# A change to a kernel

A Trainium2 kernel in Tile for eight cores. Each change is traced through the code before it is run; then its result is given, and at the end why.

## The inputs

From the reference program:

~~~python
kernel_name = 'mk_hybrid_d1_jaxref_r4_208a9e'
~~~

The reference program's inputs, by name, type and shape, before any split over the cores:

~~~text
L0_attn_a_x: bfloat16 [4, 2048, 256]
L0_attn_a_w_qkv: bfloat16 [256, 768]
L0_attn_a_w_proj: bfloat16 [256, 256]
L0_attn_a_b_proj: bfloat16 [256]
L0_attn_b_Wq: bfloat16 [256, 256]
L0_attn_b_Wk: bfloat16 [256, 256]
L0_attn_b_Wv: bfloat16 [256, 256]
L0_attn_b_Wo: bfloat16 [256, 256]
L0_ffn_CB: bfloat16 [256, 256]
L0_ffn_SCB: bfloat16 [256]
L0_ffn_bias: bfloat16 [256]
~~~

## The kernel

This version passes the check below.

~~~python
import numpy as np
import ml_dtypes
import concourse.bass as bass
import concourse.tile as tile
from concourse import mybir
BF = mybir.dt.bfloat16
F32 = mybir.dt.float32
HF = mybir.dt.float16
AF = mybir.ActivationFunctionType
ALU = mybir.AluOpType
AX = mybir.AxisListType
EPS = 1e-5
ALPHA = 16 * 0.0175
BETA = 16 * 36.75
GROUPS = [list(range(8))]
L_MIN, L_MAX = 1e-30, 1e34
RERUN_ABOVE = 0
def input_shard_spec():
    return {}
def _consts():
    eps = float(np.finfo(np.float32).eps)
    idx = np.arange(2048, dtype=np.float32)
    scale = (1.0 / (10000.0 ** (np.arange(0, 16, 2, dtype=np.float32) / 16) + eps)).astype(np.float32)
    ang = idx[:, None] * scale[None, :]
    pos = np.stack([np.sin(ang), np.cos(ang)], axis=-1).reshape(2048, 16)
    pq = np.zeros((2, 128, 2048), np.float32)
    for g in range(4):
        pq[:, 32 * g:32 * g + 16, :] = pos.T[None]
        pq[0, 32 * g + 16, 128:] = -BETA
        pq[1, 32 * g + 16, :] = 1.0
    sel = np.zeros((128, 128), np.float32)
    for g in range(4):
        sel[32 * g:32 * g + 16, 32 * g + 16] = -ALPHA
    cm = np.zeros((128, 4, 128), np.float32)
    cm[:, 0] = np.eye(128)
    cm[:, 1] = sel
    q, k = np.arange(128)[:, None], np.arange(128)[None, :]
    cm[:, 2] = np.where(k <= q, 0.0, -1e30)
    cm[:, 3] = np.where(q > k, -60000.0, 0.0)
    kk, qq = np.arange(128)[:, None], np.arange(64)[None, :]
    band = ((kk - qq >= 0) & (kk - qq <= 64)).astype(np.float32)
    vm = np.ones((2, 128, 4), np.float32)
    vm[0, :32, 0] = 0.0
    vm[1, 96:, 1] = 0.0
    eo = (np.arange(128) // 16) % 2
    vm[:, :, 2] = 1 - eo
    vm[:, :, 3] = eo
    b = ml_dtypes.bfloat16
    return pq.astype(b), cm.astype(b), band.astype(b), vm, pos.astype(b)
def _exact_consts():
    q, j = np.arange(128)[:, None], np.arange(192)[None, :]
    am = np.zeros((16, 128, 192), np.float32)
    for n in range(16):
        t = n * 128 - 32 + j
        am[n] = np.where((j - q >= 0) & (j - q <= 64) & (t >= 0) & (t < 2048), 0.0, -1e30)
    cmk = np.where(np.arange(3968)[None, :] <= np.arange(128)[:, None] + 1920, 0.0, -1e30).astype(np.float32)
    hm = (np.arange(128)[:, None] // 16 == np.arange(8)[None, :]).astype(np.float32)
    b = ml_dtypes.bfloat16
    return am.astype(b), cmk.astype(b), hm, np.eye(128).astype(np.float16)
def _exact_path(tc, ins, out, pos_tok):
    nc = tc.nc
    am_np, cmk_np, hm_np, id_np = _exact_consts()
    am_d = nc.inline_tensor(am_np, name="x_am")
    cmk_d = nc.inline_tensor(cmk_np, name="x_cmk")
    hm_d = nc.inline_tensor(hm_np, name="x_hm")
    id_d = nc.inline_tensor(id_np, name="x_id")
    pos_d = nc.inline_tensor(pos_tok, name="x_pos")
    x = ins["L0_attn_a_x"].rearrange("b t n -> (b t) n")
    PADDED = 2112
    qa_d = nc.dram_tensor("x_qa", [8192, 256], HF)
    ka_d = nc.dram_tensor("x_ka", [4 * PADDED, 256], HF)
    va_d = nc.dram_tensor("x_va", [4 * PADDED, 256], HF)
    x2_d = nc.dram_tensor("x_x2", [8192, 256], F32)
    qb_d = nc.dram_tensor("x_qb", [8192, 256], HF)
    kb_d = nc.dram_tensor("x_kb", [8192, 256], HF)
    vb_d = nc.dram_tensor("x_vb", [8192, 256], HF)
    from contextlib import ExitStack
    with ExitStack() as ctx:
        ep = lambda **k: ctx.enter_context(tc.tile_pool(**k))
        cst = ep(name="xcst", bufs=1)
        wk = ep(name="xwk", bufs=1)
        pb = ep(name="xpb", bufs=1, space=bass.MemoryType.PSUM)
        pt = ep(name="xpt", bufs=2, space=bass.MemoryType.PSUM)
        idh_t = cst.tile([128, 128], HF, name="x_idh")
        nc.sync.dma_start(out=idh_t[:], in_=id_d[:, :])
        idh = idh_t[:]
        hm = cst.tile([128, 8], F32, name="x_hmt")
        nc.sync.dma_start(out=hm[:], in_=hm_d[:, :])
        cmk = cst.tile([128, 3968], BF, name="x_cmkt")
        nc.sync.dma_start(out=cmk[:], in_=cmk_d[:, :])
        wqkv = cst.tile([128, 2, 768], BF, name="x_wqkv")
        nc.sync.dma_start(out=wqkv[:], in_=ins["L0_attn_a_w_qkv"].rearrange("(t p) n -> p t n", p=128))
        wb = cst.tile([128, 2, 768], BF, name="x_wb")
        for i, nm in enumerate(["L0_attn_b_Wq", "L0_attn_b_Wk", "L0_attn_b_Wv"]):
            nc.sync.dma_start(out=wb[:, :, 256 * i:256 * i + 256], in_=ins[nm].rearrange("(t p) n -> p t n", p=128))
        wp = cst.tile([128, 2, 256], BF, name="x_wp")
        nc.sync.dma_start(out=wp[:], in_=ins["L0_attn_a_w_proj"].rearrange("(t p) n -> p t n", p=128))
        wo = cst.tile([128, 2, 256], BF, name="x_wo")
        nc.sync.dma_start(out=wo[:], in_=ins["L0_attn_b_Wo"].rearrange("(t p) n -> p t n", p=128))
        brow = cst.tile([128, 2, 256], BF, name="x_brow")
        nc.sync.dma_start(out=brow[:, 0, :], in_=ins["L0_attn_a_b_proj"].rearrange("(o n) -> o n", o=1).to_broadcast([128, 256]))
        nc.sync.dma_start(out=brow[:, 1, :], in_=ins["L0_ffn_bias"].rearrange("(o n) -> o n", o=1).to_broadcast([128, 256]))
        cb = cst.tile([128, 2, 256], BF, name="x_cb")
        nc.sync.dma_start(out=cb[:], in_=ins["L0_ffn_CB"].rearrange("(t p) n -> p t n", p=128))
        scb = cst.tile([128, 2], BF, name="x_scb")
        nc.sync.dma_start(out=scb[:], in_=ins["L0_ffn_SCB"].rearrange("(t p) -> p t", p=128))
        scbf = cst.tile([128, 2], F32, name="x_scbf")
        nc.vector.tensor_scalar_mul(scbf[:], scb[:], 1.0 / 127.0)
        cbs = cst.tile([128, 2, 256], HF, name="x_cbs")
        for t in range(2):
            nc.vector.tensor_scalar_mul(cbs[:, t, :], cb[:, t, :], scbf[:, t:t + 1])
        eps_t = cst.tile([128, 1], F32, name="x_eps")
        nc.vector.memset(eps_t[:], EPS)
        zero = cst.tile([32, 256], HF, name="x_zero")
        nc.vector.memset(zero[:], 0.0)
        for d in (ka_d, va_d):
            for b in range(4):
                nc.sync.dma_start(out=d[b * PADDED:b * PADDED + 32, :], in_=zero[:])
                nc.sync.dma_start(out=d[b * PADDED + 2080:b * PADDED + 2112, :], in_=zero[:])
        def transposed(src, name, rows=(128,)):
            n = sum(rows)
            dst = wk.tile([128, 2, n], HF, name=name)
            ps = pt.tile([128, 2, 512], HF, name="x_pt")
            o = 0
            for s, r in zip(src, rows):
                for kt in range(2):
                    nc.tensor.transpose(ps[:, kt, o:o + r], s[:, kt * 128:(kt + 1) * 128], idh[0:r, 0:r])
                o += r
            nc.vector.tensor_copy(out=dst[:], in_=ps[:, :, 0:n])
            return dst
        cbt = cst.tile([128, 2, 256], HF, name="x_cbt")
        ps = pt.tile([128, 2, 2, 128], HF, name="x_pt")
        for kt in range(2):
            for nt in range(2):
                nc.tensor.transpose(ps[:, kt, nt, :], cbs[:, nt, kt * 128:(kt + 1) * 128], idh)
        nc.vector.tensor_copy(out=cbt[:], in_=ps[:].rearrange("p a b n -> p a (b n)"))
        def layernorm(src, name):
            st = wk.tile([128, 6], F32, name="x_st")
            mv = wk.tile([128, 2], F32, name="x_mv")
            rs = wk.tile([128, 1], F32, name="x_rs")
            yn = wk.tile([128, 256], HF, name=name)
            nc.vector.bn_stats(out=st[:], in_=src)
            nc.vector.bn_aggr(out=mv[:], in_=st[:])
            nc.scalar.activation(rs[:], mv[:, 1:2], AF.Ln, bias=eps_t[:])
            nc.scalar.activation(rs[:], rs[:], AF.Exp, scale=-0.5)
            nc.vector.tensor_scalar(yn[:], src, mv[:, 0:1], rs[:], op0=ALU.subtract, op1=ALU.mult)
            return yn
        def project(yT, w, n, c0=0):
            ps = pt.tile([128, n], F32, name="x_pt")
            for t in range(2):
                nc.tensor.matmul(ps[:], yT[:, t, 0:128], w[:, t, c0:c0 + n], start=t == 0, stop=t == 1)
            return ps
        def ffn(dst, src):
            yn = layernorm(src, "x_ynf")
            yT = transposed([yn[:]], "x_yTf")
            ps = project(yT, cbt, 256)
            tmp = wk.tile([128, 256], F32, name="x_ff")
            nc.vector.tensor_add(tmp[:], src, brow[:, 1, :])
            nc.vector.tensor_add(dst, tmp[:], ps[:])
        def softmax_pv(S, mask, K, scale, v_of, on, head):
            sm = wk.tile([128, K], F32, name="x_sm")
            nc.vector.tensor_add(sm[:], S, mask)
            m = wk.tile([128, 1], F32, name="x_m")
            nc.vector.tensor_reduce(m[:], sm[:], axis=AX.X, op=ALU.max)
            nm = wk.tile([128, 1], F32, name="x_nm")
            nc.vector.tensor_scalar_mul(nm[:], m[:], -scale)
            P = wk.tile([128, K], HF, name="x_P")
            l = wk.tile([128, 1], F32, name="x_l")
            nc.scalar.activation(P[:], sm[:], AF.Exp, bias=nm[:], scale=scale)
            nc.vector.tensor_reduce(l[:], P[:], axis=AX.X, op=ALU.add)
            r = wk.tile([128, 1], F32, name="x_r")
            nc.vector.reciprocal(r[:], l[:])
            nb = (K + 127) // 128
            PT = wk.tile([128, nb, 128], HF, name="x_PT")
            for b0 in range(0, nb, 4):
                ps = pt.tile([128, 4, 128], HF, name="x_pt")
                for i in range(b0, min(b0 + 4, nb)):
                    rows = min(128, K - 128 * i)
                    nc.tensor.transpose(ps[0:rows, i - b0, :], P[:, 128 * i:128 * i + rows], idh)
                    nc.vector.tensor_copy(out=PT[0:rows, i, :], in_=ps[0:rows, i - b0, :])
            po = pt.tile([128, 16], F32, name="x_pt")
            for i in range(nb):
                v, rows = v_of(i)
                nc.tensor.matmul(po[:], PT[0:rows, i, :], v, start=i == 0, stop=i == nb - 1)
            nc.vector.tensor_scalar_mul(on[:, 16 * head:16 * head + 16], po[:], r[:])
        with tc.For_i(0, 4, 1) as b:
            with tc.For_i(0, 16, 1) as n:
                xt = wk.tile([128, 256], BF, name="x_xt")
                nc.sync.dma_start(out=xt[:], in_=x[bass.ds(b * 2048 + n * 128, 128), :])
                yT = transposed([layernorm(xt[:], "x_yn")[:]], "x_yT")
                qkv = wk.tile([128, 768], HF, name="x_qkv")
                for c0, w in ((0, 512), (512, 256)):
                    ps = project(yT, wqkv, w, c0)
                    nc.vector.tensor_copy(out=qkv[:, c0:c0 + w], in_=ps[:])
                nc.sync.dma_start(out=qa_d[bass.ds(b * 2048 + n * 128, 128), :], in_=qkv[:, 0:256])
                nc.sync.dma_start(out=ka_d[bass.ds(b * PADDED + n * 128 + 32, 128), :], in_=qkv[:, 256:512])
                nc.sync.dma_start(out=va_d[bass.ds(b * PADDED + n * 128 + 32, 128), :], in_=qkv[:, 512:768])
        with tc.For_i(0, 4, 1) as b:
            with tc.For_i(0, 16, 1) as n:
                row = b * 2048 + n * 128
                prow = b * PADDED + n * 128
                q = wk.tile([128, 256], HF, name="x_q")
                k = wk.tile([128, 2, 256], HF, name="x_k")
                v = wk.tile([128, 2, 256], HF, name="x_v")
                xt = wk.tile([128, 256], BF, name="x_xt2")
                am = wk.tile([128, 192], BF, name="x_amt")
                pos = wk.tile([128, 16], BF, name="x_post")
                nc.sync.dma_start(out=q[:], in_=qa_d[bass.ds(row, 128), :])
                for d, t in ((ka_d, k), (va_d, v)):
                    nc.sync.dma_start(out=t[:, 0, :], in_=d[bass.ds(prow, 128), :])
                    nc.sync.dma_start(out=t[0:64, 1, :], in_=d[bass.ds(prow + 128, 64), :])
                nc.sync.dma_start(out=xt[:], in_=x[bass.ds(row, 128), :])
                nc.sync.dma_start(out=am[:], in_=am_d[bass.ds(n, 1), :, :].rearrange("o p n -> p (o n)"))
                nc.sync.dma_start(out=pos[:], in_=pos_d[bass.ds(n * 128, 128), :])
                qT = transposed([q[:]], "x_qT")
                kT = transposed([k[:, 0], k[0:64, 1]], "x_kT", (128, 64))
                on = wk.tile([128, 256], HF, name="x_on")
                for h in range(16):
                    qm = wk.tile([128, 128], HF, name="x_qm")
                    nc.vector.tensor_scalar_mul(qm[:], qT[:, h // 8, :], hm[:, h % 8:h % 8 + 1])
                    S = pb.tile([128, 2048], F32, name="x_S")
                    nc.tensor.matmul(S[:, 0:192], qm[:], kT[:, h // 8, :], start=True, stop=True)
                    softmax_pv(S[:, 0:192], am[:], 192, 0.25,
                               lambda i: (v[0:128 - 64 * i, i, 16 * h:16 * h + 16], 128 - 64 * i), on, h)
                ps = project(transposed([on[:]], "x_oT"), wp, 256)
                x1 = wk.tile([128, 256], F32, name="x_x1")
                nc.vector.tensor_add(x1[:], xt[:], brow[:, 0, :])
                nc.vector.tensor_add(x1[:], x1[:], ps[:])
                x2 = wk.tile([128, 256], F32, name="x_x2t")
                ffn(x2[:], x1[:])
                nc.sync.dma_start(out=x2_d[bass.ds(row, 128), :], in_=x2[:])
                yT = transposed([layernorm(x2[:], "x_yn3")[:]], "x_yT3")
                for i, d in enumerate((qb_d, kb_d, vb_d)):
                    ps = project(yT, wb, 256, 256 * i)
                    o = wk.tile([128, 256], HF, name=f"x_o{i}")
                    if i < 2:
                        nc.vector.tensor_add(o[:].rearrange("p (h d) -> p h d", d=16), ps[:].rearrange("p (h d) -> p h d", d=16),
                                             pos[:].unsqueeze(1).to_broadcast([128, 16, 16]))
                    else:
                        nc.vector.tensor_copy(out=o[:], in_=ps[:])
                    nc.sync.dma_start(out=d[bass.ds(row, 128), :], in_=o[:])
        outf = out.rearrange("b t n -> (b t) n")
        with tc.For_i(0, 4, 1) as b:
            kT = cst.tile([128, 2, 2048], HF, name="x_kTb")
            v = cst.tile([128, 16, 256], HF, name="x_vb_t")
            ks = cst.tile([128, 16, 256], HF, name="x_ks")
            nc.sync.dma_start(out=v[:], in_=vb_d[bass.ds(b * 2048, 2048), :].rearrange("(i p) n -> p i n", p=128))
            nc.sync.dma_start(out=ks[:], in_=kb_d[bass.ds(b * 2048, 2048), :].rearrange("(i p) n -> p i n", p=128))
            for i in range(16):
                t = transposed([ks[:, i, :]], "x_kt1")
                nc.vector.tensor_copy(out=kT[:, :, 128 * i:128 * i + 128], in_=t[:])
            with tc.For_i(0, 16, 1) as n:
                row = b * 2048 + n * 128
                q = wk.tile([128, 256], HF, name="x_qb2")
                x2 = wk.tile([128, 256], F32, name="x_x2b")
                nc.sync.dma_start(out=q[:], in_=qb_d[bass.ds(row, 128), :])
                nc.sync.dma_start(out=x2[:], in_=x2_d[bass.ds(row, 128), :])
                qT = transposed([q[:]], "x_qTb")
                mask = wk.tile([128, 2048], BF, name="x_cmask")
                nc.vector.tensor_copy(out=mask[:], in_=cmk[:, bass.ds(1920 - n * 128, 2048)])
                on = wk.tile([128, 256], HF, name="x_onb")
                for h in range(16):
                    qm = wk.tile([128, 128], HF, name="x_qmb")
                    nc.vector.tensor_scalar_mul(qm[:], qT[:, h // 8, :], hm[:, h % 8:h % 8 + 1])
                    S = pb.tile([128, 2048], F32, name="x_S")
                    for j in range(4):
                        nc.tensor.matmul(S[:, 512 * j:512 * j + 512], qm[:], kT[:, h // 8, 512 * j:512 * j + 512], start=True, stop=True)
                    softmax_pv(S[:], mask[:], 2048, 1.0 / 16, lambda i: (v[:, i, 16 * h:16 * h + 16], 128), on, h)
                ps = project(transposed([on[:]], "x_oTb"), wo, 256)
                x3 = wk.tile([128, 256], F32, name="x_x3")
                nc.vector.tensor_add(x3[:], x2[:], ps[:])
                ot = wk.tile([128, 256], BF, name="x_out")
                ffn(ot[:], x3[:])
                nc.sync.dma_start(out=outf[bass.ds(row, 128), :], in_=ot[:])
def kernel(tc: tile.TileContext, ins: dict, outs: list) -> None:
    nc = tc.nc
    out = outs[0]
    pq_np, cm_np, band_np, vm_np, pos_tok = _consts()
    pq_d = nc.inline_tensor(pq_np, name="c_pos")
    cm_d = nc.inline_tensor(cm_np, name="c_mats")
    band_d = nc.inline_tensor(band_np, name="c_band")
    vm_d = nc.inline_tensor(vm_np, name="c_vm")
    x = ins["L0_attn_a_x"].rearrange("b t n -> (b t) n")
    pid = nc.partition_id()
    par = pid % 2
    x0 = (pid // 2) * 2048
    from contextlib import ExitStack
    with ExitStack() as ctx:
        ep = lambda **k: ctx.enter_context(tc.tile_pool(**k))
        cst = ep(name="cst", bufs=1)
        wk = ep(name="wk", bufs=2)
        xin = ep(name="xin", bufs=2)
        wk3 = ep(name="wk3", bufs=4)
        pp = ep(name="pp", bufs=8)
        pa_pool = ep(name="pa_pool", bufs=4)
        w1 = ep(name="w1", bufs=1)
        psS = ep(name="psS", bufs=2, space=bass.MemoryType.PSUM)
        psO = ep(name="psO", bufs=1, space=bass.MemoryType.PSUM)
        psA = ep(name="psA", bufs=1, space=bass.MemoryType.PSUM)
        psM = ep(name="psM", bufs=2, space=bass.MemoryType.PSUM)
        nc.scalar.preload_act_table_set("natural_log_exp_and_others")
        xh, xo = [], []
        def load_x(c, eng):
            h = xin.tile([128, 3, 256], BF, name="xh")
            o = xin.tile([128, 2, 256], BF, name="xo")
            T0 = x0 + par * 256 + 512 * c
            if c == 0:
                eng.dma_start(out=h[0:32, 0, :], in_=x[bass.ds(x0 + par * 224, 32), :])
                eng.dma_start(out=h[32:128, 0, :], in_=x[bass.ds(x0 + par * 256, 96), :])
            else:
                eng.dma_start(out=h[:, 0, :], in_=x[bass.ds(x0 + par * 256 + (512 * c - 32), 128), :])
            eng.dma_start(out=h[:, 1, :], in_=x[bass.ds(x0 + par * 256 + (512 * c + 96), 128), :])
            if c == 3:
                eng.dma_start(out=h[0:32, 2, :], in_=x[bass.ds(x0 + par * 256 + (512 * c + 224), 32), :])
                eng.dma_start(out=h[32:64, 2, :], in_=x[bass.ds(x0 + 1792, 32), :])
            else:
                eng.dma_start(out=h[0:64, 2, :], in_=x[bass.ds(x0 + par * 256 + (512 * c + 224), 64), :])
            eng.dma_start(out=o[:], in_=x[bass.ds(T0, 256), :].rearrange("(i p) n -> p i n", p=128))
            xh.append(h)
            xo.append(o)
        cm = cst.tile([128, 4, 128], BF, name="cm")
        nc.scalar.dma_start(out=cm[:], in_=cm_d[:, :, :])
        wqkv = cst.tile([128, 2, 768], BF, name="wqkv")
        nc.scalar.dma_start(out=wqkv[:], in_=ins["L0_attn_a_w_qkv"].rearrange("(t p) n -> p t n", p=128))
        load_x(0, nc.sync)
        vm = cst.tile([128, 4], F32, name="vm")
        nc.scalar.dma_start(out=vm[:], in_=vm_d[bass.ds(par, 1), :, :].rearrange("o p n -> p (o n)"))
        band = cst.tile([128, 64], BF, name="band")
        nc.sync.dma_start(out=band[:], in_=band_d[:, :])
        load_x(1, nc.sync)
        brow = cst.tile([128, 2, 256], BF, name="brow")
        nc.sync.dma_start(out=brow[:, 0, :], in_=ins["L0_attn_a_b_proj"].rearrange("(o n) -> o n", o=1).to_broadcast([128, 256]))
        nc.sync.dma_start(out=brow[:, 1, :], in_=ins["L0_ffn_bias"].rearrange("(o n) -> o n", o=1).to_broadcast([128, 256]))
        wproj = cst.tile([128, 2, 256], BF, name="wproj")
        nc.sync.dma_start(out=wproj[:], in_=ins["L0_attn_a_w_proj"].rearrange("(t p) n -> p t n", p=128))
        cb = cst.tile([128, 2, 256], BF, name="cb")
        nc.sync.dma_start(out=cb[:], in_=ins["L0_ffn_CB"].rearrange("(t p) n -> p t n", p=128))
        scb = cst.tile([128, 2], BF, name="scb")
        nc.sync.dma_start(out=scb[:], in_=ins["L0_ffn_SCB"].rearrange("(t p) -> p t", p=128))
        wqkvb = cst.tile([128, 3, 2, 128], BF, name="wqkvb")
        for i, nm in enumerate(["L0_attn_b_Wq", "L0_attn_b_Wk", "L0_attn_b_Wv"]):
            nc.sync.dma_start(out=wqkvb[:, i], in_=ins[nm][:, bass.ds(par * 128, 128)].rearrange("(t p) n -> p t n", p=128))
        load_x(2, nc.sync)
        load_x(3, nc.sync)
        wo = cst.tile([128, 4, 256], BF, name="wo")
        nc.gpsimd.memset(wo[:].rearrange("p a n -> p (a n)").bitcast(F32), 0.0)
        for g in range(4):
            nc.sync.dma_start(
                out=wo[32 * g:32 * g + 16, :, :],
                in_=ins["L0_attn_b_Wo"].rearrange("(a g d) n -> g d a n", g=4, d=16)[g],
            )
        ident = cm[:, 0, :]
        idh_t = cst.tile([128, 128], HF, name="idh")
        nc.vector.tensor_copy(out=idh_t[:], in_=ident)
        idh = idh_t[:]
        wbpad = cst.tile([128, 2, 2, 2, 4, 32], BF, name="wbpad")
        nc.gpsimd.memset(wbpad[:].rearrange("p t i u g d -> p (t i u g d)").bitcast(F32), 0.0)
        for t in range(2):
            for i in range(2):
                nc.gpsimd.tensor_copy(
                    out=wbpad[:, t, i, :, :, 0:16].rearrange("p u g d -> p (u g) d"),
                    in_=wqkvb[:, i, t, :].rearrange("p (h d) -> p h d", d=16),
                )
        eps_t = cst.tile([128, 1], F32, name="eps")
        nc.vector.memset(eps_t[:], EPS)
        x2 = cst.tile([128, 4, 2, 256], F32, name="x2")
        qz = [cst.tile([128, 4, 512], HF, name=f"qz{u}") for u in range(2)]
        for q in qz:
            nc.gpsimd.memset(q[:].rearrange("p g t -> p (g t)").bitcast(F32), 0.0)
        kT = cst.tile([128, 2, 2048], HF, name="kT")
        vB = cst.tile([128, 16, 152], HF, name="vB")
        nc.gpsimd.memset(vB[:].rearrange("p k n -> p (k n)").bitcast(F32), 0.0)
        nc.gpsimd.memset(vB[:, :, 0:136].rearrange("p k (h d) -> p k h d", d=17)[:, :, :, 16:17], 1.0)
        lst = cst.tile([128, 256], F32, name="lst")
        mneg = cst.tile([128, 2, 128], BF, name="mneg")
        nc.vector.memset(mneg[:], 0.0)
        ysend = [cst.tile([128, 2, 256], HF, name=f"ysend{c}") for c in range(4)]
        osend = [cst.tile([128, 8, 2, 256], HF, name=f"osend{c}") for c in range(1)] * 4
        fsend = [cst.tile([128, 2, 256], BF, name=f"fsend{c}") for c in range(4)]
        yrecv = [cst.tile([128, 8, 2, 256], HF, name=f"yrecv{c}") for c in range(4)]
        orecv = [cst.tile([128, 8, 2, 256], HF, name=f"orecv{c}") for c in range(2)] + [yrecv[1], yrecv[0]]
        for o in osend[0:1]:
            nc.gpsimd.memset(o[:].rearrange("p s a f -> p (s a f)").bitcast(F32), 0.0)
        ones = cst.tile([128, 128], BF, name="ones")
        nc.vector.memset(ones[:], 1.0)
        flagrecv = cst.tile([128, 8, 8], F32, name="flagrecv")
        frecv = [nc.dram_tensor(f"frecv{c}", [128, 8, 2, 256], BF) for c in range(4)]
        def layernorm(dst, src, n, eng=None):
            T = len(src)
            st = wk3.tile([128, T, 6], F32, name="ln_st", tag="ln_st")
            mv = wk3.tile([128, T, 2], F32, name="ln_mv", tag="ln_mv")
            rs = wk3.tile([128, T], F32, name="ln_rs", tag="ln_rs")
            for i in range(T):
                r = n[i]
                nc.vector.bn_stats(out=st[0:r, i, :], in_=src[i])
            for i in range(T):
                r = n[i]
                nc.vector.bn_aggr(out=mv[0:r, i, :], in_=st[0:r, i, :])
            yield 0.42 * T
            groups = []
            for i in range(T):
                if groups and groups[-1][2] == n[i]:
                    groups[-1][1] = i + 1
                else:
                    groups.append([i, i + 1, n[i]])
            for a, b, r in groups:
                nc.scalar.activation(rs[0:r, a:b], mv[0:r, a:b, 1], AF.Ln, bias=eps_t[0:r, :])
            for a, b, r in groups:
                nc.scalar.activation(rs[0:r, a:b], rs[0:r, a:b], AF.Exp, scale=-0.5)
            yield 0.05
            for i in range(T):
                r = n[i]
                (eng or nc.vector).tensor_scalar(dst[i], src[i], mv[0:r, i, 0:1], rs[0:r, i:i + 1], op0=ALU.subtract, op1=ALU.mult)
            yield 0.33 * T
        def transposed(dst, src, rows, act=False):
            ps = psM.tile([128, 2, 512], HF, name="pm")
            o = 0
            for s, r in zip(src, rows):
                for kt in range(2):
                    nc.tensor.transpose(ps[:, kt, o:o + r], s[:, kt * 128:(kt + 1) * 128], idh[0:r, 0:r])
                o += r
            if act:
                nc.scalar.copy(dst, ps[:, :, 0:o])
            else:
                nc.vector.tensor_copy(out=dst, in_=ps[:, :, 0:o])
        def ffn(dst, src, pool, tag, act=False):
            srcb = pool.tile([128, 2, 256], F32, name="srcb" + tag)
            for i in range(2):
                nc.gpsimd.tensor_add(srcb[:, i], src[i], brow[:, 1, :])
            yn = pool.tile([128, 2, 256], HF, name="yn_f" + tag)
            yield from layernorm([yn[:, 0], yn[:, 1]], src, [128, 128])
            hT = pool.tile([128, 2, 256], HF, name="hT" + tag)
            transposed(hT[:], [yn[:, 0], yn[:, 1]], [128, 128], act)
            yield
            for i in range(2):
                ps = psM.tile([128, 256], F32, name="pm")
                for kt in range(2):
                    nc.tensor.matmul(ps[:], hT[:, kt, 128 * i:128 * i + 128], cbt[:, kt, :], start=kt == 0, stop=kt == 1)
                nc.vector.tensor_add(dst[i], srcb[:, i], ps[:])
            yield
        cbt = cst.tile([128, 2, 256], HF, name="cbt")
        def prep_ffn():
            scbf = cst.tile([128, 2], F32, name="scbf")
            nc.vector.tensor_scalar_mul(scbf[:], scb[:], 1.0 / 127.0)
            cbs = cst.tile([128, 2, 256], HF, name="cbs")
            for t in range(2):
                nc.vector.tensor_scalar_mul(cbs[:, t, :], cb[:, t, :], scbf[:, t:t + 1])
            pt = psM.tile([128, 2, 2, 128], HF, name="pm")
            for kt in range(2):
                for nt in range(2):
                    nc.tensor.transpose(pt[:, kt, nt, :], cbs[:, nt, kt * 128:(kt + 1) * 128], idh)
            nc.vector.tensor_copy(out=cbt[:], in_=pt[:].rearrange("p a b n -> p a (b n)"))
        def stage_a(cc, c):
            ramp = c < 2
            h = xh[c]
            yn = wk.tile([128, 3, 256], HF, name="yn")
            rows = [128, 128, 64]
            xb = wk.tile([128, 2, 256], F32, name="xb")
            for i in range(2):
                nc.gpsimd.tensor_add(xb[:, i], xo[c][:, i], brow[:, 0, :])
            yield from layernorm([yn[0:r, i] for i, r in enumerate(rows)], [h[0:r, i] for i, r in enumerate(rows)], rows, None)
            yT = wk.tile([128, 2, 320], HF, name="yT")
            transposed(yT[:], [yn[0:r, i] for i, r in enumerate(rows)], rows, ramp)
            yield
            ka = wk.tile([128, 2, 320], HF, name="ka")
            qa = wk.tile([128, 2, 4, 2, 64], HF, name="qa")
            for T in range(2):
                ps = psM.tile([128, 320], F32, name="pm")
                for t in range(2):
                    nc.tensor.matmul(ps[:], wqkv[:, t, 256 + 128 * T:384 + 128 * T], yT[:, t, :], start=t == 0, stop=t == 1)
                if ramp:
                    nc.scalar.copy(ka[:, T], ps[:])
                else:
                    nc.vector.tensor_copy(out=ka[:, T], in_=ps[:])
                if not ramp:
                    yield
                ps = psM.tile([128, 256], F32, name="pm")
                for t in range(2):
                    nc.tensor.matmul(ps[:], wqkv[:, t, 128 * T:128 * T + 128], yT[:, t, 32:288], start=t == 0, stop=t == 1)
                for e in range(2):
                    if ramp:
                        nc.scalar.mul(qa[:, T, :, e, :], ps[:].rearrange("p (s q) -> p s q", s=4), vm[:, 2 + e:3 + e])
                    else:
                        nc.vector.tensor_scalar_mul(qa[:, T, :, e, :], ps[:].rearrange("p (s q) -> p s q", s=4), vm[:, 2 + e:3 + e])
                yield
            va = wk.tile([128, 4, 16, 17], HF, name="va")
            def v_part(s):
                ps = psM.tile([128, 256], F32, name="pm")
                for t in range(2):
                    nc.tensor.matmul(ps[:], yT[:, t, 64 * s:64 * s + 128], wqkv[:, t, 512:768], start=t == 0, stop=t == 1)
                src = ps[:].rearrange("p (h d) -> p h d", d=16)
                edge = 0 if (c == 0 and s == 0) else 1 if (c == 3 and s == 3) else None
                if edge is None:
                    if ramp:
                        nc.scalar.copy(va[:, s, :, 0:16], src)
                    else:
                        nc.vector.tensor_copy(out=va[:, s, :, 0:16], in_=src)
                    nc.gpsimd.memset(va[:, s, :, 16:17], 1.0)
                else:
                    nc.vector.tensor_scalar_mul(va[:, s, :, 0:16], src, vm[:, edge:edge + 1])
                    nc.vector.tensor_copy(out=va[:, s, :, 16:17], in_=vm[:, edge:edge + 1].unsqueeze(1).to_broadcast([128, 16, 1]))
            Ps = []
            def s_part(sp, gp):
                S = psS.tile([128, 2, 512], F32, name="S")
                for si in range(2):
                    s = 2 * sp + si
                    for T in range(2):
                        for gi in range(2):
                            g = 2 * gp + gi
                            o = (si * 2 + T) * 128
                            nc.tensor.matmul(S[:, gi, o:o + 128], ka[32 * g:32 * g + 32, T, 64 * s:64 * s + 128],
                                             qa[32 * g:32 * g + 32, T, s, :, :].rearrange("p e q -> p (e q)"), start=True, stop=True)
                P = pa_pool.tile([128, 2, 512], BF, name="PA")
                nc.scalar.activation(P[:], S[:], AF.Exp, scale=0.25)
                Ps.append(P)
            def b_part(i):
                for hf, eng in enumerate([nc.vector, nc.vector]):
                    P3 = Ps[i][:, hf, :].rearrange("p (b q) -> p b q", q=64)
                    eng.tensor_mul(P3, P3, band[:].unsqueeze(1).to_broadcast([128, 8, 64]))
            on = wk.tile([128, 2, 256], HF, name="on")
            def pv_part(sp):
                pa = psA.tile([128, 512], F32, name="pa")
                for gp in range(2):
                    for si in range(2):
                        for j in range(4):
                            for gi in range(2):
                                hd = 8 * (j // 2) + 2 * (2 * gp + gi) + j % 2
                                o = (si * 4 + j) * 64
                                nc.tensor.matmul(pa[64 * si:64 * si + 64, hd * 17:hd * 17 + 17], Ps[2 * sp + gp][:, gi, o:o + 64],
                                                 va[:, 2 * sp + si, hd, :], start=True, stop=True)
                o3 = pa[:, 0:272].rearrange("p (h d) -> p h d", d=17)
                lc = lst[:, 32 * c + 16 * sp:32 * c + 16 * sp + 16]
                nc.vector.tensor_copy(out=lc, in_=o3[:, :, 16])
                r = wk.tile([128, 16], F32, name="ra")
                nc.vector.reciprocal(r[:], lc)
                nc.vector.tensor_tensor(on[:, sp].rearrange("p (h d) -> p h d", d=16), o3[:, :, 0:16],
                                        r[:].unsqueeze(2).to_broadcast([128, 16, 16]), op=ALU.mult)
            s_part(0, 0)
            v_part(0)
            yield
            s_part(0, 1)
            v_part(1)
            yield
            b_part(0)
            s_part(1, 0)
            v_part(2)
            yield
            b_part(1)
            if c == 0:
                prep_ffn()
            s_part(1, 1)
            v_part(3)
            yield
            b_part(2)
            pv_part(0)
            yield
            b_part(3)
            yield
            pv_part(1)
            yield
            oT = wk.tile([128, 2, 256], HF, name="oT")
            transposed(oT[:], [on[:, 0], on[:, 1]], [128, 128], ramp)
            yield
            x1 = wk.tile([128, 2, 256], F32, name="x1")
            for i in range(2):
                ps = psM.tile([128, 256], F32, name="pm")
                for t in range(2):
                    nc.tensor.matmul(ps[:], oT[:, t, 128 * i:128 * i + 128], wproj[:, t, :], start=t == 0, stop=t == 1)
                nc.vector.tensor_add(x1[:, i], xb[:, i], ps[:])
            yield
            yield from ffn([x2[:, c, 0], x2[:, c, 1]], [x1[:, 0], x1[:, 1]], wk, "", ramp)
            yn3 = wk.tile([128, 2, 256], HF, name="yn3")
            yield from layernorm([yn3[:, 0], yn3[:, 1]], [x2[:, c, 0], x2[:, c, 1]], [128, 128], None)
            transposed(ysend[c][:], [yn3[:, 0], yn3[:, 1]], [128, 128], ramp)
            yield
            gather(cc, c, 0, yrecv[c], ysend[c])
            yield
        def gather(cc, c, kind, dst, src):
            sem = cc.sems[kind * 4 + c]
            dst = dst[:, :, :, :]
            if kind == 1:
                inc = cc.remote_dma_broadcast_einops(dst, src[:], remote_sem=sem, rearrange="R p S a f -> S p R a f")
            else:
                inc = cc.remote_dma_broadcast_einops(dst, src[:], remote_sem=sem, repeat="R p a f -> S p R a f")
            cc.wait_inc(sem, inc, acquire=[dst])
        qs = {}
        now = [0]
        sent = {}
        def until(key, lag):
            while key not in sent or now[0] < sent[key] + lag:
                yield 0
        def qkv_b(c):
            yT = lambda t: yrecv[c][:, bass.ds((pid // 2) * 2, 2), t, :]
            cs = slice(512 * c, 512 * c + 512)
            pos = w1.tile([128, 2, 512], BF, name="pos")
            nc.sync.dma_start(out=pos[:], in_=pq_d[:, :, cs].rearrange("t p n -> p t n"))
            yield
            qT = w1.tile([128, 2, 512], HF, name="qT")
            q2 = w1.tile([128, 2, 512], BF, name="q2")
            qs[c] = wk.tile([128, 2, 512], HF, name="qs")
            def values():
                for s in range(4):
                    ps = psM.tile([128, 128], F32, name="pm")
                    for t in range(2):
                        nc.tensor.matmul(ps[:], yrecv[c][:, bass.ds((pid // 2) * 2 + s // 2, 1), t, 128 * (s % 2):128 * (s % 2) + 128].rearrange("p a f -> p (a f)"),
                                         wqkvb[:, 2, t, :], start=t == 0, stop=t == 1)
                    nc.vector.tensor_copy(out=vB[:, 4 * c + s, 0:136].rearrange("p (h d) -> p h d", d=17)[:, :, 0:16],
                                          in_=ps[:].rearrange("p (h d) -> p h d", d=16))
                    if s == 1:
                        yield 0.4
                yield 0.4
            for u in range(2):
                for i, dst in ((0, qT[:, u, :]), (1, kT[:, u, cs])):
                    ps = psM.tile([128, 512], F32, name="pm")
                    for t in range(2):
                        nc.tensor.matmul(ps[:], wbpad[:, t, i, u].rearrange("p g d -> p (g d)"), yT(t), start=t == 0, stop=t == 1)
                    nc.vector.tensor_add(dst, ps[:], pos[:, i, :])
                    if i == 0:
                        (nc.vector if c == 0 else nc.gpsimd).tensor_mul(q2[:, u], qT[:, u, :], qT[:, u, :])
                    yield 0.6
                if c == 0:
                    m = wk.tile([128, 2, 2], F32, name="mred")
                    for gp in range(2):
                        S = psS.tile([128, 2, 512], F32, name="S")
                        for gi in range(2):
                            g = 2 * gp + gi
                            nc.tensor.matmul(S[:, gi, 0:128], qT[32 * g:32 * g + 16, u, 0:128],
                                             kT[32 * g:32 * g + 16, u, 0:128], start=True, stop=True)
                        sm = wk.tile([128, 2, 128], F32, name="sm")
                        nc.vector.tensor_tensor(sm[:], S[:, :, 0:128], cm[:, 2, :].unsqueeze(1).to_broadcast([128, 2, 128]), op=ALU.add)
                        nc.vector.tensor_reduce(m[:, gp, :], sm[:], axis=AX.X, op=ALU.max)
                    nc.vector.tensor_scalar_mul(mneg[:, u, :].rearrange("p (g d) -> p g d", d=32)[:, :, 16], m[:].rearrange("p a b -> p (a b)"), -1.0)
                if u == 0:
                    yield from values()
                ps = psM.tile([128, 512], F32, name="pm")
                lo = 128 if c == 0 else 0
                if c == 0:
                    nc.tensor.matmul(ps[:, 0:128], mneg[:, u, :], ident, start=True, stop=True)
                nc.tensor.matmul(ps[:, lo:512], cm[:, 1, :], q2[:, u, lo:512], start=True, stop=True)
                nc.vector.tensor_add(qs[c][:, u], qT[:, u, :], ps[:])
                sent["qs", c, u] = now[0]
                yield 0.6
        def put_q(c, u):
            for g in range(4):
                gs = slice(32 * g, 32 * g + 32)
                nc.vector.tensor_copy(out=qz[u][gs, g, :], in_=qs[c][gs, u, :])
        pend = []
        def flush():
            for c, u, kb, Ps, O in pend:
                lo = max(0, 128 * (kb - 4 * c))
                nkb = 4 * c + 4
                for g in range(4):
                    hd = 17 * (4 * u + g)
                    nc.tensor.matmul(O[32 * g:32 * g + 32, lo:512], vB[:, kb, hd:hd + 32], Ps[g],
                                     start=kb == 0, stop=kb == nkb - 1, tile_position=(0, 32 * g))
                if kb == nkb - 1:
                    finish(c, u, O)
            pend.clear()
        def finish(c, u, O):
            ot = wk.tile([128, 16, 32], F32, name="ot")
            nc.vector.transpose(ot[:].rearrange("p a b -> p (a b)"), O[:])
            lc = lst[:, 128 + 16 * (2 * c + u):144 + 16 * (2 * c + u)]
            (nc.vector if c == 3 else nc.gpsimd).tensor_copy(out=lc, in_=ot[:, :, 16])
            r = wk.tile([128, 16], F32, name="rb")
            nc.vector.reciprocal(r[:], ot[:, :, 16])
            on = wk.tile([128, 16, 32], HF, name="onb")
            nc.vector.tensor_tensor(on[:], ot[:], r[:].unsqueeze(2).to_broadcast([128, 16, 32]), op=ALU.mult)
            ob = w1.tile([128, 512], HF, name="ob")
            nc.vector.transpose(ob[:], on[:].rearrange("p a b -> p (a b)"))
            nc.vector.tensor_copy(out=osend[c][:, bass.ds((pid // 2) * 2, 2), u, :], in_=ob[:].rearrange("p (a f) -> p a f", a=2))
            sent["o", c, u] = now[0]
            clock[1] += 1.7
        def attn_b(c, u):
            nkb = 4 * c + 4
            O = None
            for kb in range(nkb):
                lo = max(0, 128 * (kb - 4 * c))
                first = c == 0 and kb == 0
                w = 512 - lo
                Ps = []
                per = 4 if lo >= 256 else 2
                for g0 in range(0, 4, per):
                    S = psS.tile([128, 2, 512], F32, name="S")
                    S4 = S[:].rearrange("p b (h n) -> p (b h) n", n=256)[:, :, 0:w] if per == 4 else S[:, :, lo:512]
                    for gi in range(per):
                        g = g0 + gi
                        nc.tensor.matmul(S4[:, gi, :], kT[:, u, 128 * kb:128 * kb + 128],
                                         qz[u][:, g, lo:512], start=True, stop=first is False)
                        if first:
                            nc.tensor.matmul(S4[:, gi, 0:128], ident, cm[:, 3, :], start=False, stop=True)
                    P = pp.tile([128, 1024], BF, name="P")
                    P4 = P[:, 0:per * w].rearrange("p (h n) -> p h n", n=w)
                    nc.scalar.activation(P4, S4, AF.Exp, scale=1.0 / 16)
                    if kb >= 4 * c and not first:
                        nc.gpsimd.affine_select(out=P4[:, :, 0:128], in_=P4[:, :, 0:128], pattern=[[0, per], [1, 128]],
                                                compare_op=ALU.is_ge, fill=0.0, base=0, channel_multiplier=-1)
                    Ps += [P4[:, gi, :] for gi in range(per)]
                    last = g0 + per == 4
                    if last and (len(pend) == 2 or (pend and pend[-1][2] == 4 * pend[-1][0] + 3)):
                        flush()
                    if kb == nkb - 1 and last:
                        sent["attn", c, u] = now[0]
                    yield w * per / 1024
                if O is None:
                    O = psO.tile([128, 512], F32, name="po")
                pend.append((c, u, kb, Ps, O))
        def o_gather(cc, c):
            yield from until(("o", c, 1), 3)
            gather(cc, c, 1, orecv[c], osend[c])
        def tail(cc, c):
            x3 = w1.tile([128, 2, 256], F32, name="x3")
            for i in range(2):
                ps = psM.tile([128, 256], F32, name="pm")
                for a in range(4):
                    nc.tensor.matmul(ps[:], orecv[c][:, bass.ds((pid // 2) * 2 + a // 2, 1), a % 2, 128 * i:128 * i + 128].rearrange("p o f -> p (o f)"), wo[:, a, :], start=a == 0, stop=a == 3)
                nc.vector.tensor_add(x3[:, i], x2[:, c, i], ps[:])
                yield
            yield from ffn([fsend[c][:, 0], fsend[c][:, 1]], [x3[:, 0], x3[:, 1]], w1, "t", None)
            yield
            gather(cc, c, 2, frecv[c], fsend[c])
            o4 = out.rearrange("b (c p i t) n -> c b t p i n", c=4, p=2, i=2, t=128)
            for b in range(4):
                nc.sync.dma_start(out=o4[c, b], in_=frecv[c][:, 2 * b:2 * b + 2, :, :])
        def step(g, n=1):
            for _ in range(n):
                if next(g, 1) == 1:
                    return False
            return True
        def drain(*gs):
            for g in gs:
                for _ in g:
                    pass
        def chain(*gs):
            for g in gs:
                yield from g
        def pause(n):
            for _ in range(n):
                yield
        ET = mybir.EngineType
        with tc.collective(replica_groups=GROUPS, sems=13,
                           shared_outs=[t[:] for t in yrecv + orecv[0:2] + [flagrecv]] + [t[:, :, :, :] for t in frecv]) as cc, \
                tc.manual_schedule(engines={ET.PE, ET.Activation, ET.DVE, ET.Pool}):
            def a_chain():
                for c in range(1, 4):
                    yield from stage_a(cc, c)
                    sent["y", c] = now[0]
            def q_chain():
                for c in range(4):
                    yield from until(("y", c), 7)
                    yield from qkv_b(c)
            def p_chain():
                for c in range(4):
                    for u in range(2):
                        yield from until(("qs", c, u), 0)
                        if c > 0:
                            yield from until(("attn", c - 1, u), 0)
                        put_q(c, u)
                        sent["q", c, u] = now[0]
                        yield 0.8
            def t_chain():
                for c in range(3):
                    yield from o_gather(cc, c)
                    yield from until(("o", c, 1), 12)
                    yield from tail(cc, c)
            a0, ac, qc, pc, tch = stage_a(cc, 0), a_chain(), q_chain(), p_chain(), t_chain()
            step(a0, 6)
            k = 0
            while step(a0):
                k += 1
                if k % 3 == 0:
                    step(ac)
            sent["y", 0] = -7
            step(ac, 8)
            clock = [0.0, 0.0]
            def beside(w):
                now[0] += 1
                clock[0] += w * (1.3 if ("attn", 1, 1) not in sent else 0.97)
                for g in (pc, qc, ac, tch):
                    if clock[1] > clock[0]:
                        break
                    cost = next(g, 0)
                    clock[1] = max(clock[1], clock[0] - 1.5) + (0.6 if cost is None else cost)
            for c in range(4):
                for u in range(2):
                    k = 0
                    while ("q", c, u) not in sent:
                        now[0] += 1
                        step(pc)
                        step(qc)
                        k += 1
                        if k % 2 or c > 0:
                            step(ac)
                    for w in attn_b(c, u):
                        beside(w)
            flush()
            now[0] += 100
            drain(tch)
            gather(cc, 3, 1, orecv[3], osend[3])
            good = w1.tile([128, 256], F32, name="good")
            nc.vector.tensor_scalar(good[:], lst[:], L_MAX, None, op0=ALU.is_le)
            okm = w1.tile([128, 256], F32, name="okm")
            nc.vector.scalar_tensor_tensor(okm[:], lst[:], L_MIN, good[:], op0=ALU.is_ge, op1=ALU.mult)
            oks = w1.tile([128, 1], F32, name="oks")
            nc.vector.tensor_reduce(oks[:], okm[:], axis=AX.X, op=ALU.min)
            bad = w1.tile([128, 1], BF, name="bad")
            nc.vector.tensor_scalar(bad[:], oks[:], -1.0, 1.0, op0=ALU.mult, op1=ALU.add)
            ps = psM.tile([128, 8], F32, name="pm")
            nc.tensor.matmul(ps[:], ones[:], bad[:].to_broadcast([128, 8]), start=True, stop=True)
            flag = w1.tile([128, 8], F32, name="flag")
            nc.vector.tensor_copy(out=flag[:], in_=ps[:])
            inc = cc.remote_dma_broadcast_einops(flagrecv[:], flag[:], remote_sem=cc.sems[12], repeat="R p f -> S p R f")
            cc.wait_inc(cc.sems[12], inc, acquire=[flagrecv[:]])
            last = tail(cc, 3)
            step(last, 4)
            fsum = w1.tile([128, 1], F32, name="fsum")
            nc.vector.tensor_reduce(fsum[:], flagrecv[:].rearrange("p r f -> p (r f)"), axis=AX.X, op=ALU.max)
            flag_i = cst.tile([128, 1], mybir.dt.int32, name="flag_i")
            nc.vector.tensor_copy(out=flag_i[:], in_=fsum[:])
            drain(last)
        rerun = nc.values_load(flag_i[0:1, 0:1], min_val=0, max_val=2048)
    with tc.If(rerun > RERUN_ABOVE):
        _exact_path(tc, ins, out, pos_tok)
~~~

## The check

Each version is built for the chip and then run in the instruction-level simulator with its race detector on. The run must end, and the outputs must be finite and agree with the reference within bounds. A version can fail by a data race, a semaphore race, a deadlock, NaN or inf, wrong values, a read of memory that it has not written, or a refusal by the build. The simulator fills memory that was never written with NaN and refuses most reads of bytes that still belong to an earlier tile. Tile gives a tile its slot at its first write; tiles of one tag take their slots in the order in which the code first writes them, while other ready work may be reordered; a deadlock over slots is found when the kernel is built. The race detector takes semaphore waits and drains, with what follows from them, as order. Queue order serves between TensorE's matmuls and transposes, except in the row-tile case below; on another engine it does not order a compute instruction's write after an earlier compute instruction's read, whatever the distance. It also counts as data races, when nothing orders them, two engines on one PSUM bank and 32-partition quadrant, reads included; two matmuls from different row tiles of one tiling mode into one bank and quadrant; and two Pool instructions in which different Q7 cores both read or both write the same 16 partitions, the cores being counted from each operand's start partition. A wait on an engine's compute instruction covers its earlier compute instructions. Most reads of SBUF or PSUM bytes last written under another tensor's name are refused, padding included.

## Change 1, to the kernel above

~~~diff
--- before.py
+++ after.py
@@ -384,7 +384,8 @@
         ones = cst.tile([128, 128], BF, name="ones")
         nc.vector.memset(ones[:], 1.0)
         flagrecv = cst.tile([128, 8, 8], F32, name="flagrecv")
-        frecv = [nc.dram_tensor(f"frecv{c}", [128, 8, 2, 256], BF) for c in range(4)]
+        frecv3 = yrecv[2][:].bitcast(BF).rearrange("p r i n -> p i r n")
+        frecv = [nc.dram_tensor(f"frecv{c}", [128, 8, 2, 256], BF) for c in range(3)]
         def layernorm(dst, src, n, eng=None):
             T = len(src)
             st = wk3.tile([128, T, 6], F32, name="ln_st", tag="ln_st")
@@ -737,7 +738,7 @@
             for _ in range(n):
                 yield
         ET = mybir.EngineType
-        with tc.collective(replica_groups=GROUPS, sems=13,
+        with tc.collective(replica_groups=GROUPS, sems=15,
                            shared_outs=[t[:] for t in yrecv + orecv[0:2] + [flagrecv]] + [t[:, :, :, :] for t in frecv]) as cc, \
                 tc.manual_schedule(engines={ET.PE, ET.Activation, ET.DVE, ET.Pool}):
             def a_chain():
@@ -762,6 +763,57 @@
                     yield from o_gather(cc, c)
                     yield from until(("o", c, 1), 12)
                     yield from tail(cc, c)
+                yield from until(("o", 3, 0), 3)
+                gather_u(cc, 0)
+            def gather_u(cc, u):
+                sem = cc.sems[(7, 11)[u]]
+                dst = orecv[3][:, :, u, :]
+                inc = cc.remote_dma_broadcast_einops(dst, osend[3][:, :, u, :], remote_sem=sem, rearrange="R p S f -> S p R f")
+                cc.wait_inc(sem, inc, acquire=[dst])
+            def last_tail():
+                both = psS.tile([128, 2, 512], F32, name="S")
+                ps = [both[:, i, 0:256] for i in range(2)]
+                for u in range(2):
+                    for i in range(2):
+                        for p in range(2):
+                            nc.tensor.matmul(ps[i], orecv[3][:, bass.ds((pid // 2) * 2 + p, 1), u, 128 * i:128 * i + 128].rearrange("p o f -> p (o f)"),
+                                             wo[:, 2 * p + u, :], start=u == 0 and p == 0, stop=u == 1 and p == 1)
+                    if u == 0:
+                        yield
+                x3 = [w1.tile([128, 256], F32, name=f"x3_{i}") for i in range(2)]
+                srcb = w1.tile([128, 2, 256], F32, name="srcbt")
+                yn = w1.tile([128, 2, 256], HF, name="yn_ft")
+                hT = w1.tile([128, 2, 256], HF, name="hTt")
+                st = wk3.tile([128, 2, 6], F32, name="ln_st", tag="ln_st")
+                mv = wk3.tile([128, 2, 2], F32, name="ln_mv", tag="ln_mv")
+                rs = wk3.tile([128, 2], F32, name="ln_rs", tag="ln_rs")
+                for i in range(2):
+                    nc.vector.tensor_add(x3[i][:], x2[:, 3, i], ps[i])
+                    nc.vector.bn_stats(out=st[:, i, :], in_=x3[i][:])
+                    nc.vector.bn_aggr(out=mv[:, i, :], in_=st[:, i, :])
+                    nc.gpsimd.tensor_add(srcb[:, i], x3[i][:], brow[:, 1, :])
+                    nc.scalar.activation(rs[:, i:i + 1], mv[:, i, 1:2], AF.Ln, bias=eps_t[:])
+                    nc.scalar.activation(rs[:, i:i + 1], rs[:, i:i + 1], AF.Exp, scale=-0.5)
+                yield
+                for i in range(2):
+                    nc.vector.tensor_scalar(yn[:, i], x3[i][:], mv[:, i, 0:1], rs[:, i:i + 1], op0=ALU.subtract, op1=ALU.mult)
+                    pt = psM.tile([128, 2, 128], HF, name="pm")
+                    for kt in range(2):
+                        nc.tensor.transpose(pt[:, kt, :], yn[:, i, kt * 128:(kt + 1) * 128], idh)
+                    nc.scalar.copy(hT[:, :, 128 * i:128 * i + 128], pt[:])
+                o4 = out.rearrange("b (c p i t) n -> c i b t p n", c=4, p=2, i=2, t=128)
+                for i in range(2):
+                    ps2 = psM.tile([128, 256], F32, name="pm")
+                    for kt in range(2):
+                        nc.tensor.matmul(ps2[:], hT[:, kt, 128 * i:128 * i + 128], cbt[:, kt, :], start=kt == 0, stop=kt == 1)
+                    nc.vector.tensor_add(fsend[3][:, i], srcb[:, i], ps2[:])
+                    sem = cc.sems[13 + i]
+                    inc = cc.remote_dma_broadcast_einops(frecv3[:, i], fsend[3][:, i], remote_sem=sem, repeat="R p n -> S p R n")
+                    cc.wait_inc(sem, inc, acquire=[frecv3[:, i]])
+                yield
+                for i in range(2):
+                    for b in range(4):
+                        (nc.sync if b % 2 else nc.scalar).dma_start(out=o4[3, i, b], in_=frecv3[:, i, 2 * b:2 * b + 2, :])
             a0, ac, qc, pc, tch = stage_a(cc, 0), a_chain(), q_chain(), p_chain(), t_chain()
             step(a0, 6)
             k = 0
@@ -770,7 +822,7 @@
                 if k % 3 == 0:
                     step(ac)
             sent["y", 0] = -7
-            step(ac, 8)
+            step(ac, 3)
             clock = [0.0, 0.0]
             def beside(w):
                 now[0] += 1
@@ -788,14 +840,16 @@
                         step(pc)
                         step(qc)
                         k += 1
-                        if k % 2 or c > 0:
+                        if k % 2 == 0 or c > 0:
                             step(ac)
                     for w in attn_b(c, u):
                         beside(w)
             flush()
             now[0] += 100
             drain(tch)
-            gather(cc, 3, 1, orecv[3], osend[3])
+            last = last_tail()
+            gather_u(cc, 1)
+            step(last)
             good = w1.tile([128, 256], F32, name="good")
             nc.vector.tensor_scalar(good[:], lst[:], L_MAX, None, op0=ALU.is_le)
             okm = w1.tile([128, 256], F32, name="okm")
@@ -810,8 +864,7 @@
             nc.vector.tensor_copy(out=flag[:], in_=ps[:])
             inc = cc.remote_dma_broadcast_einops(flagrecv[:], flag[:], remote_sem=cc.sems[12], repeat="R p f -> S p R f")
             cc.wait_inc(cc.sems[12], inc, acquire=[flagrecv[:]])
-            last = tail(cc, 3)
-            step(last, 4)
+            step(last)
             fsum = w1.tile([128, 1], F32, name="fsum")
             nc.vector.tensor_reduce(fsum[:], flagrecv[:].rearrange("p r f -> p (r f)"), axis=AX.X, op=ALU.max)
             flag_i = cst.tile([128, 1], mybir.dt.int32, name="flag_i")
~~~

### Trace

1. Hunks in order.
 - `frecv3` replaces the fourth DRAM buffer by a BF view of `yrecv[2]`, reordered to `p i r n`; `frecv` keeps three.
 - `sems` goes from 13 to 15.
 - `t_chain` ends with `gather_u(cc, 0)`. New `gather_u` uses sems 7 and 11 and half-slices of `orecv[3]` (which is `yrecv[0]`) and `osend[3]`. New `last_tail` uses one psS tile, four psM tiles, w1 tags `x3_0`, `x3_1`, `srcbt`, `yn_ft`, `hTt`, the `ln_*` tags, and sems 13 and 14.
 - `step(ac, 8)` becomes 3, and `k % 2` becomes `k % 2 == 0`.
 - The ending emits `gather_u(cc, 1)`, one step of `last`, the flag, one more step, then a drain.

2. `frecv3` shape. `yrecv[2]` is [128, 8, 2, 256] HF; the BF view has the same element size. `frecv3[:, i]` is [128, 8, 256] and its source `fsend[3][:, i]` is [128, 256]. `repeat="R p n -> S p R n"` has the form of the flag's `"R p f -> S p R f"`. The index 3 was used only by `tail(cc, 3)`, which is gone. `t_chain` runs c = 0..2, so `frecv[c]` stays in range. Does the bitcast read bytes under another name? `osend` and `qz` are memset through `.bitcast(F32)` and read as HF, so a bitcast keeps the tensor's identity.

3. Semaphores. `gather` uses `kind*4+c`. The calls left are kind 0 with c = 0..3 (0–3), kind 1 with c = 0..2 (4–6) and kind 2 with c = 0..2 (8–10). Free are 7 and 11, taken by `(7, 11)[u]`; the flag has 12, the halves 13 and 14. Every index is below 15, and each semaphore has one broadcast and one wait. No wait can be met by another transfer's increments.

4. Can a peer's u=0 half land in `orecv[3]`, which is `yrecv[0]`, while this core still reads `yrecv[0]`? The readers are the matmuls of `qkv_b(0)`. A peer's `gather_u(0)` reads what its `finish(3, 0)` wrote, after its `attn_b(3, 0)`, which needs its `qkv_b(3)`, hence `yrecv[3]` from all eight cores. This core sends `ysend[3]` at the end of `stage_a(3)`. Its transposes follow the matmuls of `qkv_b(0)` on TensorE, since `qkv_b(0)` ends around `attn_b(0, ·)` while step 9 puts the end of `stage_a(3)` far later. MATMULs start and complete in program order by the Trainium skill's TensorE page. The chain is closed.

5. Can a peer's `frecv3` write meet this core's reads of `yrecv[2]` in `qkv_b(2)`? The peer computes `fsend[3]` from u=1 data and waits on sem 11 for every sender. This core's u=1 send follows `finish(3, 1)`, which follows its PV matmuls, which follow `qkv_b(2)` on PE. Closed as well. The halves i=0 and i=1 are disjoint 512-byte pieces in each r row, and the two u halves of `orecv[3]` likewise.

6. `osend` is one tile four times. `gather_u(0)` reads plane u=0; `finish(3, 1)` writes plane u=1: disjoint. `until(("o", 3, 0), 3)` places the send after the u=0 write. If it has not fired in `beside`, `now[0] += 100` and `drain(tch)` emit it before `last_tail`. `gather_u` is defined before any generator runs. The einops `"R p S f -> S p R f"` is the older form with `a` fixed.

7. Indices of the new projection. The old pairing is `orecv[... + a // 2]`, plane `a % 2`, `wo[:, a]`. The new one has sender p, plane u, `wo[:, 2 * p + u]`: a=0 is (0,0), a=1 is (0,1), a=2 is (1,0), a=3 is (1,1). All four are covered. `start` is at u=0,p=0 and `stop` at u=1,p=1.
 Do the two open groups clear each other's bits? `both` is [128, 2, 512] F32, 2 KiB per i, so each i has its own bank; a `first_mm` clears one bank only. The flag matmul between them uses psM. VectorE reads bank 0 of `both` after its last write while PE may write bank 1, a different bank. Banks: psS 4, psO 1, psA 1, psM 2, total 8, unchanged.

8. The rest of `last_tail`. `x3[i]` takes one PSUM input. GpSimd reads `x3`, `brow` and writes `srcb`, all SBUF. Ln then Exp per column matches `layernorm`. `pt` is [128, 2, 128] HF with unit step and even runs, so the transposes write aligned pairs. pm tiles go pt0, pt1, ps2_0, ps2_1 through two slots; ps2_0 waits for the copy of pt0, which depends on nothing later. `hT` columns match. All of `fsend[3][:, i]` is written before its broadcast.
 Output: `"b (c p i t) n -> c i b t p n"` indexed `[3, i, b]` gives [t, p, n] = [128, 2, 256], matching `frecv3[:, i, 2b:2b+2, :]`. The four b values and two i values cover the chunk. The reads follow `acquire=[frecv3[:, i]]`.

9. Pacing. Does less `ac` progress break an order that only pacing holds? `osend` is shared, so gather(c) must be emitted before `finish(c+1, 0)`. ac stands at 6 + 3 = 9 of stage 1's 25 steps. The loop for q(0,0) runs k = 1..7 and adds 3 steps where it added 4. Before q(1,0) the loop steps ac every trip until `y 1` plus lag 7 and the projection, so ac stands near 38 when `attn_b(1, 0)` starts, about as before. `attn_b(1, 0)` has 14 rounds; `finish(0, 1)` falls near round 2, and lag 3 leaves about nine rounds plus the start of `attn_b(1, 1)` for one poll of `tch`. With qc waiting at cost 0, a round spends about 0.6 of 1.3, so `tch` is polled. Later windows are longer (22 and 30 rounds). No overrun is seen, though the clock was not run round by round.
 Slots: at ac = 9 `Ps` holds three of four PA slots. No psM tile spans a yield, and stage_a instances in `ac` are sequential. No cycle forms.

10. Cross-core hang? PE waits for sem 7 after every core has emitted `gather_u(0)` and `gather_u(1)`; neither send needs that PE wait. The flag's matmul comes behind it, the same on each core. No circle appears.

11. Space, since w1 grows by 2 × 1024 bytes. cst: 112416. wk: 25888 × 2 = 51776. xin: 5120. wk3: 640. pp: 16384. pa_pool: 8192. w1: 15488 + 2048 = 17536. The sum is 212064. The Trainium skill's SBUF page gives about 208 KiB usable, 212992 bytes, so 928 remain. Tight, but it fits with 32-byte padding counted. `srcbt`, `yn_ft` and `hTt` reuse tags. Any builder constants in the same memory would have to stay under 928 bytes; the printed lines do not show them.

12. Weighing. The riskiest new access is the remote write into `yrecv[2]`; it closes on the wait for all senders' u=1 halves in `gather_u`. What remains is the thin SBUF margin, then the pacing around the shared `osend`. Neither is shown to fail, so the version is expected to pass.

Verdict before the run: it passes the check (chance of passing: 77 in 100).

### Result

The version passed the check.

## Why change 1 passed

A near version deadlocked:

~~~text
concourse.bass_interp.DeadlockException: Deadlock detected!
Tile pm_2923 (needed by I-2924, InstMatmult from kernel.py::861) is waiting for a slot of tag 'pm' (without tag= or offset=, a tile's tag is its name) of pool 'psM' (bufs=2); all of that tag's slots are held by pm_2909, pm_2910.
If the tiles on a line above must be live at the same time, raise bufs= for their tag or give some of them another tag.
Core 0, ins I-2926, InstTensorCopy from kernel.py::863 deadlocked waiting for instruction I-2924, InstMatmult from kernel.py::861 to complete in instruction I-2926
[cut]
~~~

From that version to this one:

~~~diff
--- before.py
+++ after.py
@@ -772,9 +772,10 @@
                 cc.wait_inc(sem, inc, acquire=[dst])
             def last_tail():
-                ps = [psM.tile([128, 256], F32, name="pm") for _ in range(2)]
+                both = psS.tile([128, 2, 512], F32, name="S")
+                ps = [both[:, i, 0:256] for i in range(2)]
                 for u in range(2):
                     for i in range(2):
                         for p in range(2):
-                            nc.tensor.matmul(ps[i][:], orecv[3][:, bass.ds((pid // 2) * 2 + p, 1), u, 128 * i:128 * i + 128].rearrange("p o f -> p (o f)"),
+                            nc.tensor.matmul(ps[i], orecv[3][:, bass.ds((pid // 2) * 2 + p, 1), u, 128 * i:128 * i + 128].rearrange("p o f -> p (o f)"),
                                              wo[:, 2 * p + u, :], start=u == 0 and p == 0, stop=u == 1 and p == 1)
                     if u == 0:
@@ -788,5 +789,5 @@
                 rs = wk3.tile([128, 2], F32, name="ln_rs", tag="ln_rs")
                 for i in range(2):
-                    nc.vector.tensor_add(x3[i][:], x2[:, 3, i], ps[i][:])
+                    nc.vector.tensor_add(x3[i][:], x2[:, 3, i], ps[i])
                     nc.vector.bn_stats(out=st[:, i, :], in_=x3[i][:])
                     nc.vector.bn_aggr(out=mv[:, i, :], in_=st[:, i, :])
~~~

The fragile place is the gap between the two halves of `last_tail`. The first `step(last)` starts both accumulations with the u=0 half. The flag code then takes a `pm` tile for `nc.tensor.matmul(ps[:], ones[:], ...)`. Only the second `step(last)` emits the u=1 matmuls and the adds into `x3[i]` that finish with the accumulators.

psM has `bufs=2`. The near version made both accumulators `pm` tiles. Its message has `pm_2923` waiting with both slots held by `pm_2909` and `pm_2910`: the flag tile, and the two accumulators. The hunk header of change 1 puts the copy into `flag` at line 864, and the near version is one line shorter before that place, so its `InstMatmult` at line 861 is the flag matmul and its `InstTensorCopy` at line 863 is the copy into `flag`. The slots could be freed only by instructions written after the flag matmul, and `tc.manual_schedule` keeps PE in the written order, so it waited on work behind it.

The rule comes from the message: a tile whose tag has no free slot waits for one, and tiles that must be live together need enough slots.

Here `both = psS.tile([128, 2, 512], F32, name="S")` keeps the sums in another pool, with no S tile written while it is live. The flag tile, `pt` and `ps2` share psM, and each is released by a reader that needs no later `pm` tile. The two sums lie in separate 2 KiB banks, so the `start` of one leaves the other's bits alone, as the Trainium skill's PSUM page has it.

On a chip. No chip run of this version is shown, and a pass in the simulator leaves that open.

The trace in hindsight. The forecast was right. Step 7 holds the deciding fact, "The flag matmul between them uses psM", beside the sums placed in psS, but it uses it for banks and accumulation bits; the slot wait that the near version met is not drawn there. Step 8 runs the four later `pm` tiles through two slots correctly; it leaves out the flag tile in front of them, but its argument holds with that tile too. Step 12 ranked the remote write into `yrecv[2]` as riskiest; the near run points to psM slots instead.

Recounted and right: 25 steps, 9, three added against four, 14, 22 and 30 rounds, 212064 bytes and, before any builder constants, 928 left of the page's 208 KiB. The result settles the two open doubts for this version, the SBUF margin and the pacing around `osend`; both rested partly on the unseen builder or on an unfinished clock count.

To carry over. When an accumulation is split under `tc.manual_schedule` so that other code is emitted between its halves, count the slots of its pool tag held across the gap, and check that every tile first written in the gap can get a slot without an instruction that comes after it.
